# A change to a kernel

A Trainium2 kernel in raw Bass. Each change is traced through the code before it is run; then its result is given, and at the end why.

## The inputs

The reference program's inputs, by name, type and shape:

~~~text
x: float32 [4, 256, 256]
ctx_2048: float32 [4, 1601, 256]
mask_BxSx4224_bf0: bool [4, 256, 528]
L0_xattn_wq: float32 [256, 256]
L0_xattn_wk: float32 [256, 256]
L0_xattn_wv: float32 [256, 256]
L0_xattn_wo: float32 [256, 256]
L0_ffn_gate_w: float32 [32, 256]
L0_ffn_Wg: float32 [32, 256, 96]
L0_ffn_Wu: float32 [32, 256, 96]
L0_ffn_Wd: float32 [32, 96, 256]
L0_ffn_cWg: float32 [16, 256, 128]
L0_ffn_cWu: float32 [16, 256, 128]
L0_ffn_cWd: float32 [16, 128, 256]
L1_xattn_Wq: float32 [256, 2048]
L1_xattn_Wk: float32 [256, 512]
L1_xattn_Wv: float32 [256, 512]
L1_xattn_Wo: float32 [2048, 256]
L1_xattn_q_norm_w: float32 [128]
L1_xattn_k_norm_w: float32 [128]
L1_ffn_w_gate: float32 [1024, 256]
L1_ffn_w_up: float32 [1024, 256]
L1_ffn_w_down: float32 [256, 1024]
L1_ffn_ln_weight: float32 [1024]
~~~

## The kernel

This version passes the check below. Parts that the changes do not touch are left out, as marked.

~~~python
from contextlib import ExitStack
import concourse.bass as bass
from concourse import mybir
ALU = mybir.AluOpType
ACT = mybir.ActivationFunctionType
AX = mybir.AxisListType
F32 = mybir.dt.float32
F32R = mybir.dt.float32r
BF16 = mybir.dt.bfloat16
U32 = mybir.dt.uint32
P = 128
BANK = 512
HI, LO = 0, 1
PARTS = [(HI, HI), (HI, LO), (LO, HI)]
LN_EPS = 1e-5
class Signal:
    def __init__(self, sem, per_round, before=0):
        self.sem, self.per_round, self.before = sem, per_round, before
    def level(self, rnd, k):
        return rnd * self.per_round + (self.before + k)
# ... lines 21 to 29 left out
    def counted(self, name, per_round, before=0):
        return Signal(self.sem(name), per_round, before)
def f32(ap):
    return ap.bitcast(F32)
def cached_attention(nc, x_sb, eye, half_power, x, kv_cache, wq, wk, wv, wo):
    B, S, D = x.shape
# ... lines 36 to 47 left out
    with ExitStack() as ctx:
        r = Room(nc, ctx, "ca")
        sb, ps, sem, counted = r.sb, r.ps, r.sem, r.counted
# ... lines 51 to 95 left out
        w_in = sem("w_in")
# ... lines 97 to 119 left out
        def _(sp):
            sp.dma_start(x_sb[:, :, :], x.rearrange("b (t p) d -> p (b t) d", p=P)).then_inc(x_in, 16)
            for n, src in enumerate((wq, wk, wv, wo)):
                sp.dma_start(w_raw[:, n, :, :], src.rearrange("(c p) d -> p c d", p=P)).then_inc(w_in, 16)
            sp.wait_ge(cleared, 3)
            with sp.Fori(0, B) as b:
                sp.wait_ge(v_lo.sem, v_lo.level(b, 0))
                sp.wait_ge(exped.sem, exped.level(b, 0))
                row = kv_cache[bass.ds(b, 1), :, :]
                sp.dma_start(cache[:, 0:FULL, :],
                             row[:, 0:FULL * P, :].rearrange("b (t p) d -> p (b t) d", p=P)
                             ).then_inc(cache_in.sem, 16)
                sp.dma_start(cache[0:REST, FULL, :], row[:, FULL * P:KV, :].rearrange("b p d -> p (b d)")
                             ).then_inc(cache_in.sem, 16)
        @block.gpsimd
        def _(pool):
# ... lines 136 to 140 left out
            with pool.Fori(0, B) as b:
# ... lines 142 to 145 left out
                nc.gpsimd.tensor_tensor(v[:, LO, 0:KT, :], cache[:, :, :], f32(v[:, HI, 0:KT, :]),
                                        ALU.subtract).then_inc(v_lo.sem, 1)
        @block.scalar
        def _(act):
            for n in range(4):
                act.wait_ge(w_turned, n + 1)
                nc.scalar.activation(w[:, n, HI, :, :], ps_s[:, n, :].rearrange("p (c e) -> p c e", c=DC), ACT.Copy
# ... lines 153 to 156 left out
            with act.Fori(0, B) as b:
                def move_hi(m):
                    act.wait_ge(ready.sem, ready.level(b, m + 1))
                    src, dst = moves[m]
                    nc.scalar.activation(dst(HI), src, ACT.Copy).then_inc(hi.sem, 1)
                for m in range(M_CACHE):
                    move_hi(m)
                nc.scalar.activation(v[:, HI, 0:KT, :], cache[:, :, :], ACT.Copy).then_inc(v_hi.sem, 1)
# ... lines 165 to 174 left out
        def _(dve):
            dve.wait_ge(x_in, 16)
            for n in range(4):
                dve.wait_ge(w_hi, n + 1)
                nc.vector.tensor_tensor(w[:, n, LO, :, :], ps_s[:, n, :].rearrange("p (c e) -> p c e", c=DC), f32(w[:, n, HI, :, :]),
                                        ALU.subtract).then_inc(w_lo, 1)
            dve.sem_inc(lo.sem, 1)
            dve.sem_inc(added.sem, 1)
            with dve.Fori(0, B) as b:
                def move_lo(m):
                    dve.wait_ge(hi.sem, hi.level(b, m + 1))
                    src, dst = moves[m]
                    nc.vector.tensor_tensor(dst(LO), src, f32(dst(HI)), ALU.subtract).then_inc(lo.sem, 1)
# ... lines 188 to 198 left out
                for t in range(QT):
                    nc.vector.tensor_scalar(xn[:, t, :], x_sb[:, bass.ds(b * QT + t, 1), :]
                                            .rearrange("p a d -> p (a d)"), mean_var[:, t, 0:1],
                                            rstd[:, t:t + 1], ALU.subtract, ALU.mult).then_inc(xn_ready.sem, 1)
# ... lines 203 to 224 left out
        def _(pe):
            pe.wait_ge(w_in, 64)
# ... lines 227 to 233 left out
            with pe.Fori(0, B) as b:
                def free(m):
                    pe.wait_ge(lo.sem, lo.level(b, m + 1))
                def product(out, lhs, rhs, first, last):
                    for n, (a, c) in enumerate(PARTS):
                        mm = nc.tensor.matmul(out, lhs(a), rhs(c), start=first and n == 0, stop=last and n == 2)
# ... lines 240 to 314 left out
def experts(nc, x_sb, eye, half_power, gate_w, wg, wu, wd, cwg, cwu, cwd):
    TT, D = x_sb.shape[1], x_sb.shape[2]
    T = TT * P
    E = gate_w.shape[0]
    I = wg.shape[2]
# ... lines 320 to 330 left out
    with ExitStack() as ctx:
        r = Room(nc, ctx, "ex")
        sb, ps, sem, counted = r.sb, r.ps, r.sem, r.counted
# ... lines 334 to 403 left out
        def _(sp):
            sp.dma_start(gate[:, :], gate_w).then_inc(gate_in, 16)
            def load(i, u):
                n = width[u]
                gu = raw[u][:, 0:2 * DC * n].rearrange("p (m c i) -> p m c i", m=2, c=DC)
                for m, src in enumerate(((wg, wu), (wg, wu), (cwg, cwu))[u]):
                    e = 2 * i + u if u < 2 else i
                    sp.dma_start(gu[:, m, :, :], src[bass.ds(e, 1), :, :].rearrange("e (p c) i -> p (e c) i", p=P)
                                 ).then_inc(raw_in[u].sem, 16)
                src = (wd, wd, cwd)[u]
                sp.dma_start(raw[u][0:n, 2 * DC * n:2 * DC * n + D],
                             src[bass.ds(e, 1), :, :].rearrange("e i d -> (e i) d")).then_inc(raw_in[u].sem, 16)
            sp.wait_ge(cleared, 2)
            for u in range(U):
                load(0, u)
            def ahead(i):
                for u in range(U):
                    sp.wait_ge(w_lo[u].sem, w_lo[u].level(i, 0))
                    load(i, u)
            with sp.Fori(1, ROUNDS) as i:
                ahead(i)
        @block.gpsimd
        def _(pool):
# ... lines 427 to 432 left out
            def w_low(i, u):
                pool.wait_ge(w_hi[u].sem, w_hi[u].level(i, 1))
                nc.gpsimd.tensor_tensor(w[u][:, LO, :], raw[u][:, :], f32(w[u][:, HI, :]), ALU.subtract
# ... lines 436 to 438 left out
            def body(i, first, last):
                for u in range(U):
                    n = width[u]
                    for h in range(HALVES):
                        pool.wait_ge(a_hi.sem, a_hi.level(i, u * HALVES + h + 1))
                        nc.gpsimd.tensor_tensor(aT[u][0:n, LO, h * BANK:(h + 1) * BANK], act_gu[0:n, h, :],
                                                f32(aT[u][0:n, HI, h * BANK:(h + 1) * BANK]), ALU.subtract
                                                ).then_inc(a_lo.sem, 1)
                    slot, at = turn(i, u)
                    if not (last and u > 0):
# ... lines 449 to 451 left out
        def _(act):
            for m in range(HALVES * DC + 1):
                act.wait_ge(turned, m + 1)
                src, dst = turned_moves[m]
                nc.scalar.activation(dst(HI), src, ACT.Copy).then_inc(turned_hi, 1)
            act.wait_ge(above_ready, 1)
            nc.scalar.activation(top_exp[:, :, :], above[:, :, :], ACT.Exp).then_inc(exp_ready, 1)
            def w_high(i, u, waits):
# ... lines 460 to 462 left out
                nc.scalar.activation(w[u][:, HI, :], raw[u][:, :], ACT.Copy).then_inc(w_hi[u].sem, 1)
            w_high(0, 0, False)
            w_high(0, 1, False)
            def body(i, first, last):
                for u in range(U):
# ... lines 468 to 473 left out
                    for h in range(HALVES):
# ... lines 475 to 477 left out
                        nc.scalar.activation(aT[u][0:n, HI, h * BANK:(h + 1) * BANK], act_gu[0:n, h, :], ACT.Copy
                                             ).then_inc(a_hi.sem, 1)
                    slot, at = turn(i, u)
                    if not (last and u > 0):
# ... lines 482 to 484 left out
        def _(dve):
# ... lines 486 to 493 left out
            for t in range(TT):
                nc.vector.tensor_scalar(xn[:, t, :], x_sb[:, t, :], mean_var[:, t, 0:1], rstd[:, t:t + 1],
                                        ALU.subtract, ALU.mult).then_inc(xn_ready, 1)
            for m in range(HALVES * DC + 1):
                dve.wait_ge(turned_hi, m + 1)
                src, dst = turned_moves[m]
                nc.vector.tensor_tensor(dst(LO), src, f32(dst(HI)), ALU.subtract).then_inc(turned_lo, 1)
# ... lines 501 to 513 left out
            nc.vector.tensor_tensor(above[:, :, :], top[:, :, 0:TOP], top[:, :, 0:1].broadcast_to([P, TT, TOP]),
                                    ALU.subtract).then_inc(above_ready, 1)
# ... lines 516 to 540 left out
            def body(i, first, last):
# ... lines 542 to 560 left out
        def _(pe):
            def product(out, lhs, rhs, first, last):
                for n, (a, c) in enumerate(PARTS):
                    mm = nc.tensor.matmul(out, lhs(a), rhs(c), start=first and n == 0, stop=last and n == 2)
# ... lines 565 to 608 left out
            def body(i, first, last):
# ... lines 610 to 614 left out
                        down(i - 1, U - 1, False)
            rounds(pe, body)
            down(ROUNDS - 1, U - 1, False)
def grouped_attention(nc, x_sb, eye, half_power, encoder, wq, wk, wv, wo, q_norm_w, k_norm_w):
    TT, D = x_sb.shape[1], x_sb.shape[2]
    B, KV, _ = encoder.shape
    QT = TT // B
    S = QT * P
    DH = q_norm_w.shape[0]
    G = wk.shape[1] // DH
    HG = wq.shape[1] // (G * DH)
    DC = D // P
    FULL = KV // P
    REST = KV - FULL * P
    KT = FULL + 1
    COLS_EVEN = KV + KV % 2
    NB = -(-KV // BANK)
    RMS_EPS = 1e-6
    STEPS = HG * QT
    KVJ = (KT + 1) // 2
    ENCJ = 6 + DC
    TB = 3
    K_EARLY = 8
    WQ, WKV, WO = DC * HG * DH, DC * 2 * DH, HG * D
    assert DH == P and DC == 2 and QT == 2 and HG == 4 and G == 4 and NB == 4 and FULL == 12
    HALF = 2 * BANK
    key_tiles = [range(0, 4), range(4, 8), range(8, 12), range(12, 13)]
    JOBS = len(key_tiles)
    RING = ("xT", "encT", "q", "kv", "qT", "kT", "pT", "y")
    ROW = [("encT", m, G) for m in (0, 3, 1, 4, 2, 5, 6, 7)]
    def step_plan(n, last):
        g, s = n // STEPS, n % STEPS
        turn = [("pT", (n - 1) * JOBS + k, 0) for k in range(JOBS)] if 1 <= n <= STEPS * G else []
        more, to = [], g + 1
        if n < STEPS * G and not (last and g == G - 1):
            more = {0: [("q", 0, to), ("q", 1, to), ("q_eps", 0, to)],
                    1: [("q_scale", 0, to)],
                    2: [("kv", 0, to), ("kv", 1, to), ("kv", 2, to)],
                    3: [("qT", 0, to), ("qT", 1, to)],
                    4: [("kv", 3, to), ("k_eps", 0, to), ("kv", 4, to)],
                    5: [("k_scale", 0, to), ("kT", 0, to), ("kT", 1, to)],
                    6: [("kv", 5, to), ("kv", 6, to), ("k_eps", 1, to)],
                    7: [("k_scale", 1, to), ("kT", 2, to), ("kT", 3, to)]}[s]
        if s == 4 and 0 < g < G:
            more = [("y", g - 1, 0)] + more
        if not last:
            more = more + {(G - 2, 5): [("norm", 0, G)], (G - 2, 6): ROW[:2], (G - 2, 7): [("xT", 0, G)] + ROW[2:4],
                           (G - 1, 0): ROW[4:6], (G - 1, 1): ROW[6:]}.get((g, s), [])
        out = []
        while turn or more:
            if turn:
                out.append(turn.pop(0))
            if more:
                out.append(more.pop(0))
        return out
    PROLOGUE = ([("norm", 0, 0)] + [("encT", m, 0) for m in range(ENCJ)] + [("xT", 0, 0)]
                + [("q", 0, 0), ("q", 1, 0), ("q_eps", 0, 0)] + [("kv", j, 0) for j in range(4)]
                + [("k_eps", 0, 0), ("q_scale", 0, 0)] + [("kv", j, 0) for j in range(4, KVJ)]
                + [("k_eps", 1, 0), ("qT", 0, 0), ("qT", 1, 0), ("k_scale", 0, 0), ("kT", 0, 0), ("kT", 1, 0),
                   ("k_scale", 1, 0), ("kT", 2, 0), ("kT", 3, 0)])
# ... lines 675 to 680 stand in the diff
    def places(entries):
        at, n, a = {}, 0, 0
        for e in entries:
            if e[0] in RING:
                a += e[0] != "y"
                at[e] = (n, a)
                n += 1
        return at, n, a
    pro_at, PRO, PRO_ACT = places(PROLOGUE)
    body_at, BODY, BODY_ACT = places([e for p in plans[False] for e in p])
    last_at, _, _ = places([e for p in plans[True] for e in p])
    assert BODY % TB == 0
    with ExitStack() as ctx:
        r = Room(nc, ctx, "ga")
        sb, ps, sem, counted = r.sb, r.ps, r.sem, r.counted
        w_in_raw = sb("w_in_raw", [P, WQ + WKV])
        w_in = sb("w_in", [P, 2, WQ + WKV], F32R)
        w_out_raw = sb("w_out_raw", [P, WO])
        w_out = sb("w_out", [P, 2, WO], F32R)
        norm_w = sb("norm_w", [P, 2])
        qk_w = sb("qk_w", [P, 1])
        fence = sb("fence", [P, 1])
        enc = sb("enc", [P, KT, D])
        encT = sb("encT", [P, 2, DC, COLS_EVEN], F32R)
        stats = sb("stats", [P, QT, 6])
        mean_var = sb("mean_var", [P, QT, 2])
        var_eps = sb("var_eps", [P, QT])
        rstd = sb("rstd", [P, QT])
        hT = sb("hT", [P, 2, DC, S], F32R)
        q_sq = sb("q_sq", [P, QT * HG])
        q_sq_eps = sb("q_sq_eps", [P, QT * HG])
        q_scale = sb("q_scale", [P, QT * HG])
        k_sq = sb("k_sq", [P, KT])
        k_sq_eps = sb("k_sq_eps", [P, KT])
        k_scale = sb("k_scale", [P, KT])
        qn = sb("qn", [P, QT, HG * DH])
        xn = qn[:, :, 0:D]
        kn = sb("kn", [P, KT, DH])
        qT = [sb(f"qT{i}", [P, 2, HG, S], F32R) for i in range(2)]
        kT = [sb(f"kT{i}", [P, 2, COLS_EVEN], F32R) for i in range(2)]
        v = [sb(f"v{i}", [P, 2, KT, DH], F32R) for i in range(2)]
        probs = [sb(f"probs{i}", [P, KV]) for i in range(2)]
        bank_max = sb("bank_max", [P, NB])
        neg_max = sb("neg_max", [P, 2])
        half_sum = sb("half_sum", [P, 2, 2])
        row_sum = sb("row_sum", [P, 1])
        inv_sum = sb("inv_sum", [P, 4])
        inv_rows = sb("inv_rows", [P, S])
        out_n = sb("out_n", [P, S])
        pT = sb("pT", [P, 2, KT, S], F32R)
        oT = sb("oT", [P, 2, HG, S], F32R)
        ps_s = ps("ps_s", [P, NB, BANK])
        ps_t = ps("ps_t", [P, TB, BANK])
        ps_m = ps("ps_m", [P, 2, S])
        cleared = sem("cleared")
        norm_in = sem("norm_in")
        qk_ready = sem("qk_ready")
# ... lines 738 to 745 stand in the diff
        stat = counted("stat", 4)
        var_ready = counted("var_ready", 1)
        rstd_ready = counted("rstd_ready", 1)
        xn_ready = counted("xn_ready", 1)
        q_eps = counted("q_eps", 1)
        q_scaled = counted("q_scaled", 1)
        q_normed = counted("q_normed", 1)
        k_eps = counted("k_eps", 2)
        k_scaled = counted("k_scaled", 2)
        k_normed = counted("k_normed", 2)
        full = counted("full", BODY, before=PRO)
        read = counted("read", BODY_ACT, before=PRO_ACT)
        empty = counted("empty", BODY, before=PRO)
        scores = counted("scores", N_STEPS * NB)
        maxed = counted("maxed", N_STEPS)
        neg_ready = counted("neg_ready", N_STEPS)
        exped = counted("exped", 2 * N_STEPS)
        summed = counted("summed", N_STEPS)
        inverted = counted("inverted", N_STEPS)
        UNITS = N_STEPS // QT
        out_ready = counted("out_ready", UNITS)
        inv_here = counted("inv_here", UNITS)
        out_here = counted("out_here", UNITS)
        out_hi = counted("out_hi", UNITS)
        out_lo = counted("out_lo", UNITS)
        block = ctx.enter_context(nc.Block())
        class Rows:
            def __init__(self, b, last):
                self.b, self.last, self.at = b, last, last_at if last else body_at
            def place(self, e):
                return self.at[e][0]
            def bank(self, e):
                return (self.at[e][0] + PRO) % TB
            def full(self, e):
                return full.sem, full.level(self.b, self.at[e][0] + 1)
            def read(self, e):
                return read.sem, read.level(self.b, self.at[e][1])
            def empty(self, e):
                return empty.sem, empty.level(self.b, self.at[e][0] + 1)
            def before(self, e):
                return empty.sem, empty.level(self.b, self.at[e][0] - TB + 1)
        class Start(Rows):
            def __init__(self):
                self.b, self.last, self.at = 0, False, pro_at
            def bank(self, e):
                return self.at[e][0] % TB
            def full(self, e):
                return full.sem, self.at[e][0] + 1
            def read(self, e):
                return read.sem, self.at[e][1]
            def empty(self, e):
                return empty.sem, self.at[e][0] + 1
            def before(self, e):
                return empty.sem, self.at[e][0] - TB + 1
        def rows(eng, body):
            with eng.Fori(0, B - 1) as b:
                body(b, False)
            body(B - 1, True)
        def enc_block(m):
            return [(4 * (m % 3) + k, m // 3) for k in range(4)] if m < 6 else [(FULL, m - 6)]
        def kv_tiles(j):
            tiles = range(2 * j, min(2 * j + 2, KT))
            return tiles, P if tiles[-1] < FULL else REST
        def ring_parts(e, bank, p):
            kind, m, _ = e
            src = ps_t[:, bank, :]
            if kind == "xT":
                return src.rearrange("p (c s) -> p c s", c=DC), lambda s: hT[:, s, :, :]
            if kind == "encT":
                if m < 6:
                    at = 4 * (m % 3) * P
                    return src, lambda s: encT[:, s, m // 3, at:at + 4 * P]
                return src[:, 0:REST], lambda s: encT[:, s, m - 6, FULL * P:KV]
            if kind == "qT":
                return (src.rearrange("p (h s) -> p h s", h=HG),
                        lambda s: qT[p][:, s, :, m * P:(m + 1) * P])
            if kind == "kT":
                a = key_tiles[m][0] * P
                n = P * len(key_tiles[m]) if m < JOBS - 1 else REST
                return src[:, 0:n], lambda s: kT[p][:, s, a:a + n]
            step, k = m // JOBS, m % JOBS
            t, a, n = step % QT, key_tiles[k][0], len(key_tiles[k])
            top = P if a < FULL else REST
            return (src[0:top, 0:n * P].rearrange("p (k s) -> p k s", k=n),
                    lambda s: pT[0:top, s, a:a + n, t * P:(t + 1) * P])
        @block.sync
        def _(sp):
            sp.dma_start(norm_w[:, 0:1], q_norm_w.rearrange("(p a) -> p a", a=1)).then_inc(norm_in, 16)
            sp.dma_start(norm_w[:, 1:2], k_norm_w.rearrange("(p a) -> p a", a=1)).then_inc(norm_in, 16)
            sp.wait_ge(cleared, 5)
            def load_encoder(b):
                row = encoder[bass.ds(b, 1), :, :]
                sp.dma_start(enc[:, 0:FULL, :], row[:, 0:FULL * P, :].rearrange("b (t p) d -> p (b t) d", p=P)
# ... lines 839 to 848 stand in the diff
                                 ).then_inc(w_in_in.sem, 16)
            def load_out(g):
                sp.dma_start(w_out_raw[:, :].rearrange("p (h d) -> p h d", h=HG),
# ... lines 852 to 861 stand in the diff
                    load_encoder(b + 1)
                for g in range(G):
# ... lines 864 to 870 stand in the diff
            rows(sp, body)
        @block.gpsimd
        def _(pool):
            nc.gpsimd.memset(kn[:, FULL, :], 0.0).then_inc(cleared, 1)
            nc.gpsimd.memset(k_sq[:, FULL:KT], 1.0).then_inc(cleared, 1)
# ... lines 876 to 884 stand in the diff
                if kind == "norm":
                    pool.wait_ge(var_ready.sem, var_ready.level(b, 1))
                    nc.gpsimd.tensor_tensor(rstd[:, :], var_eps[:, :], half_power[:, 0:QT], ALU.pow
                                            ).then_inc(rstd_ready.sem, 1)
                if kind == "q_eps":
                    pool.wait_ge(q_eps.sem, q_eps.level(n, 1))
                    nc.gpsimd.tensor_tensor(q_scale[:, :], q_sq_eps[:, :], half_power[:, 0:QT * HG], ALU.pow
                                            ).then_inc(q_scaled.sem, 1)
                if kind == "k_eps":
                    a, z = ((0, K_EARLY), (K_EARLY, KT))[m]
# ... lines 895 to 904 stand in the diff
                    for e in plans[last][n]:
                        small(e, b + 1, b * G + e[2])
                    if n >= 4 and n % 2 == 0:
                        u = (n - 4) // 2
# ... lines 909 to 926 stand in the diff
                    return
                act.wait_ge(*rows_.full(e))
                bank = rows_.bank(e)
                if kind == "q":
                    for h in range(HG):
                        last_one = nc.scalar.activation(qn[:, m, h * DH:(h + 1) * DH],
                                                        ps_t[:, bank, h * DH:(h + 1) * DH], ACT.Square,
                                                        accum_out=q_sq[:, m * HG + h:m * HG + h + 1])
                elif kind == "kv":
                    tiles, top = kv_tiles(m)
                    src = ps_t[0:top, bank, 0:len(tiles) * 2 * DH].rearrange("p (t m d) -> p t m d", m=2, d=DH)
                    for i, tile in enumerate(tiles):
                        nc.scalar.activation(kn[0:top, tile, :], src[:, i, 0, :], ACT.Square,
                                             accum_out=k_sq[0:top, tile:tile + 1])
                    last_one = nc.scalar.activation(v[p][0:top, HI, tiles[0]:tiles[-1] + 1, :], src[:, :, 1, :],
                                                    ACT.Copy)
                else:
                    src, dst = ring_parts(e, bank, p)
# ... lines 945 to 956 stand in the diff
                    if k == 0:
                        act.wait_ge(neg_ready.sem, neg_ready.level(b, n + 1))
                    a, z = ((0, HALF), (HALF, KV))[k]
                    nc.scalar.activation(probs[n % 2][:, a:z],
                                         ps_s[:, :, :].rearrange("p n m -> p (n m)")[:, a:z], ACT.Exp,
                                         bias=neg_max[:, n % 2:n % 2 + 1],
                                         accum_out=half_sum[:, n % 2, k:k + 1]).then_inc(exped.sem, 1)
                for n in range(N_STEPS + DRAIN):
                    g, s = n // STEPS, n % STEPS
                    plan = plans[last][n]
                    u = (n - 4) // 2
                    with_out = n >= 4 and n % 2 == 0
                    if with_out:
                        act.wait_ge(out_ready.sem, out_ready.level(b, u + 1))
                        nc.scalar.activation(inv_rows[:, :], ps_m[:, 1, :], ACT.Copy
                                             ).then_inc(inv_here.sem, 1)
                    jobs = [e for e in plan if e[0] in RING and e[0] != "y"]
                    a, z = EXP_AT
                    for e in jobs[:a]:
                        ring(row, e, e[2] % 2)
                    if n < N_STEPS:
                        exp(n, 0)
                    for e in jobs[a:z]:
                        ring(row, e, e[2] % 2)
                    if n < N_STEPS:
                        exp(n, 1)
                    for e in jobs[z:]:
                        ring(row, e, e[2] % 2)
                    if with_out:
                        act.wait_ge(out_here.sem, out_here.level(b, u + 1))
# ... lines 987 to 995 stand in the diff
                        nc.scalar.activation(w_out[:, HI, :], w_out_raw[:, :], ACT.Copy).then_inc(w_out_hi.sem, 1)
            rows(act, body)
        @block.vector
        def _(dve):
            dve.wait_ge(norm_in, 32)
            nc.vector.tensor_tensor(qk_w[:, :], norm_w[:, 0:1], norm_w[:, 1:2], ALU.mult).then_inc(qk_ready, 1)
            dve.wait_ge(cleared, 5)
            def norm(b):
                for t in range(QT):
                    nc.vector.bn_stats(stats[:, t, :], x_sb[:, bass.ds(b * QT + t, 1), :]
                                       .rearrange("p a d -> p (a d)")).then_inc(stat.sem, 1)
                dve.wait_ge(stat.sem, stat.level(b, QT))
                nc.vector.memset(fence[:, :], 0.0)
                for t in range(QT):
                    nc.vector.bn_aggr(mean_var[:, t, :], stats[:, t, :]).then_inc(stat.sem, 1)
                dve.wait_ge(stat.sem, stat.level(b, 2 * QT))
                nc.vector.tensor_scalar(var_eps[:, :], mean_var[:, :, 1], LN_EPS, None, ALU.add
                                        ).then_inc(var_ready.sem, 1)
                dve.wait_ge(rstd_ready.sem, rstd_ready.level(b, 1))
                for t in range(QT):
                    last_one = nc.vector.tensor_scalar(xn[:, t, :], x_sb[:, bass.ds(b * QT + t, 1), :]
                                                       .rearrange("p a d -> p (a d)"), mean_var[:, t, 0:1],
                                                       rstd[:, t:t + 1], ALU.subtract, ALU.mult)
                last_one.then_inc(xn_ready.sem, 1)
            def entry(rows_, e, b, b_next, n):
                kind, m, _ = e
                p = e[2] % 2
                if kind == "norm":
                    norm(b_next)
                elif kind == "q_eps":
                    nc.vector.tensor_scalar(q_sq_eps[:, :], q_sq[:, :], DH * RMS_EPS, None, ALU.add
                                            ).then_inc(q_eps.sem, 1)
                elif kind == "q_scale":
                    dve.wait_ge(q_scaled.sem, q_scaled.level(n, 1))
                    heads = qn[:, :, :].rearrange("p t (h d) -> p (t h) d", d=DH)
                    nc.vector.tensor_tensor(heads, heads, q_scale[:, :].unsqueeze(2)
                                            .broadcast_to([P, QT * HG, DH]), ALU.mult).then_inc(q_normed.sem, 1)
                elif kind == "k_eps":
                    a, z = ((0, K_EARLY), (K_EARLY, KT))[m]
                    nc.vector.tensor_scalar(k_sq_eps[:, a:z], k_sq[:, a:z], 1.0 / DH, RMS_EPS, ALU.mult, ALU.add
                                            ).then_inc(k_eps.sem, 1)
                elif kind == "k_scale":
                    a, z = ((0, K_EARLY), (K_EARLY, KT))[m]
                    dve.wait_ge(k_scaled.sem, k_scaled.level(n, m + 1))
                    nc.vector.tensor_tensor(kn[:, a:z, :], kn[:, a:z, :], k_scale[:, a:z].unsqueeze(2)
                                            .broadcast_to([P, z - a, DH]), ALU.mult).then_inc(k_normed.sem, 1)
                elif kind == "y":
                    dve.wait_ge(*rows_.full(e))
                    tokens = x_sb[:, bass.ds(b * QT, QT), :]
                    nc.vector.tensor_tensor(tokens, tokens, ps_t[:, rows_.bank(e), :]
                                            .rearrange("p (t d) -> p t d", t=QT), ALU.add).then_inc(empty.sem, 1)
                else:
                    dve.wait_ge(*rows_.read(e))
                    bank = rows_.bank(e)
                    if kind == "q":
                        ins = nc.vector.tensor_copy(qn[:, m, :], ps_t[:, bank, :])
                    elif kind == "kv":
                        tiles, top = kv_tiles(m)
                        src = ps_t[0:top, bank, 0:len(tiles) * 2 * DH].rearrange("p (t m d) -> p t m d", m=2, d=DH)
                        at = slice(tiles[0], tiles[-1] + 1)
                        nc.vector.tensor_copy(kn[0:top, at, :], src[:, :, 0, :])
                        ins = nc.vector.tensor_tensor(v[p][0:top, LO, at, :], src[:, :, 1, :],
                                                      f32(v[p][0:top, HI, at, :]), ALU.subtract)
                    elif kind == "kT":
                        src, dst = ring_parts(e, bank, p)
                        ins = nc.vector.scalar_tensor_tensor(dst(LO), src, qk_w[:, 0:1], f32(dst(HI)),
                                                             ALU.mult, ALU.subtract)
                    else:
                        src, dst = ring_parts(e, bank, p)
                        ins = nc.vector.tensor_tensor(dst(LO), src, f32(dst(HI)), ALU.subtract)
# ... lines 1066 to 1069 left out
            def body(b, last):
                row = Rows(b, last)
# ... lines 1072 to 1075 left out
                                                           ps_s[:, k, 0:min(BANK, KV - k * BANK)], AX.X, ALU.max)
                    last_one.then_inc(maxed.sem, 1)
                    dve.wait_ge(maxed.sem, maxed.level(b, n + 1))
                    nc.vector.tensor_reduce(neg_max[:, n % 2:n % 2 + 1], bank_max[:, :], AX.X, ALU.max,
                                            negate=True).then_inc(neg_ready.sem, 1)
                def invert(n):
                    dve.wait_ge(exped.sem, exped.level(b, 2 * n + 2))
                    nc.vector.tensor_tensor(row_sum[:, :], half_sum[:, n % 2, 0:1], half_sum[:, n % 2, 1:2],
                                            ALU.add).then_inc(summed.sem, 1)
                    dve.wait_ge(summed.sem, summed.level(b, n + 1))
                    nc.vector.reciprocal(inv_sum[:, n % 4:n % 4 + 1], row_sum[:, :]).then_inc(inverted.sem, 1)
                for n in range(N_STEPS + DRAIN):
                    if n < N_STEPS:
                        largest(n)
                    if 1 <= n <= N_STEPS:
                        invert(n - 1)
                    if n >= 4 and n % 2 == 0:
                        u = (n - 4) // 2
                        dve.wait_ge(inv_here.sem, inv_here.level(b, u + 1))
                        if u:
                            dve.wait_ge(out_lo.sem, out_lo.level(b, u))
                        nc.vector.tensor_tensor(out_n[:, :], ps_m[:, 0, :], inv_rows[:, :], ALU.mult
                                                ).then_inc(out_here.sem, 1)
                    for e in plans[last][n]:
                        entry(row, e, b, b + 1, b * G + e[2])
            rows(dve, body)
        @block.tensor
        def _(pe):
            def product(out, lhs, rhs, first, last):
                for n, (a, c) in enumerate(PARTS):
                    mm = nc.tensor.matmul(out, lhs(a), rhs(c), start=first and n == 0, stop=last and n == 2)
                return mm
            pe.wait_ge(cleared, 5)
            def ring(rows_, e, b_next, n):
                kind, m, _ = e
                if kind not in RING:
                    return
                bank = rows_.bank(e)
                out = ps_t[:, bank, :]
                if rows_.place(e) >= TB or rows_.at is not pro_at:
                    pe.wait_ge(*rows_.before(e))
                if kind == "xT":
                    pe.wait_ge(xn_ready.sem, xn_ready.level(b_next, 1))
                    for c in range(DC):
                        for t in range(QT):
                            mm = nc.tensor.transpose(out[:, (c * QT + t) * P:(c * QT + t + 1) * P],
                                                     xn[:, t, c * P:(c + 1) * P], eye[:, :])
                elif kind == "encT":
                    if m == 0:
                        pe.wait_ge(enc_in.sem, enc_in.level(b_next, 32))
                    for k, (tile, c) in enumerate(enc_block(m)):
                        top = P if tile < FULL else REST
                        at = k * P
                        mm = nc.tensor.transpose(out[:, at:at + top], enc[0:top, tile, c * P:(c + 1) * P],
                                                 eye[0:top, 0:top])
                elif kind == "q":
                    if m == 0:
                        pe.wait_ge(w_in_lo.sem, w_in_lo.level(n, 1))
                        if ("xT", 0, e[2]) in rows_.at:
                            pe.wait_ge(*rows_.empty(("xT", 0, e[2])))
                    for c in range(DC):
# ... lines 1137 to 1142 stand in the diff
                        top = P if tile < FULL else REST
                        for c in range(DC):
                            mm = product(out[0:top, i * 2 * DH:(i + 1) * 2 * DH],
                                         lambda s: encT[:, s, c, tile * P:tile * P + top],
                                         lambda s: w_in[:, s, WQ + c * 2 * DH:WQ + (c + 1) * 2 * DH],
                                         c == 0, c == DC - 1)
                elif kind == "qT":
                    pe.wait_ge(q_normed.sem, q_normed.level(n, 1))
                    for h in range(HG):
                        mm = nc.tensor.transpose(out[:, h * P:(h + 1) * P], qn[:, m, h * DH:(h + 1) * DH], eye[:, :])
                elif kind == "kT":
                    pe.wait_ge(k_normed.sem, k_normed.level(n, 1 if key_tiles[m][-1] < K_EARLY else 2))
                    for k, tile in enumerate(key_tiles[m]):
                        top = P if tile < FULL else REST
                        mm = nc.tensor.transpose(out[:, k * P:k * P + top], kn[0:top, tile, :], eye[0:top, 0:top])
                elif kind == "pT":
                    step, k = m // JOBS, m % JOBS
                    pe.wait_ge(exped.sem, exped.level(rows_.b, 2 * step + k // 2 + 1))
                    for i, tile in enumerate(key_tiles[k]):
                        top = P if tile < FULL else REST
                        mm = nc.tensor.transpose(out[0:top, i * P:(i + 1) * P],
                                                 probs[step % 2][:, tile * P:tile * P + top], eye[:, :])
                elif kind == "y":
                    pe.wait_ge(w_out_lo.sem, w_out_lo.level(rows_.b * G + m, 1))
                    pe.wait_ge(out_lo.sem, out_lo.level(rows_.b, (m + 1) * HG))
                    for t in range(QT):
                        for h in range(HG):
                            mm = product(out[:, t * D:(t + 1) * D], lambda s: oT[:, s, h, t * P:(t + 1) * P],
                                         lambda s: w_out[:, s, h * D:(h + 1) * D], h == 0, h == HG - 1)
                mm.then_inc(full.sem, 1)
            start = Start()
            for e in PROLOGUE:
                ring(start, e, 0, 0)
            def body(b, last):
                row = Rows(b, last)
                def score(n):
                    g, s = n // STEPS, n % STEPS
                    h, t, p = s // QT, s % QT, g % 2
                    for k in range(NB):
                        if s == 0 and k == 0:
                            pe.wait_ge(*(row.empty(("kT", JOBS - 1, g)) if g else (empty.sem, empty.level(b, 0))))
                        if n and k in (0, 2):
                            pe.wait_ge(exped.sem, exped.level(b, 2 * (n - 1) + k // 2 + 1))
                        a, z = k * BANK, min((k + 1) * BANK, COLS_EVEN)
                        mm = product(ps_s[:, k, 0:z - a], lambda s: qT[p][:, s, h, t * P:(t + 1) * P],
                                     lambda s: kT[p][:, s, a:z], True, True)
                        mm.then_inc(scores.sem, 1)
                def weigh(u, k):
                    if k == 0:
                        pe.wait_ge(*row.empty(("pT", (2 * u + 1) * JOBS + JOBS - 1, 0)))
                        if u:
                            pe.wait_ge(out_here.sem, out_here.level(b, u))
                    values = v[u // HG % 2]
                    for tile in key_tiles[k]:
                        top = P if tile < FULL else REST
                        product(ps_m[:, 0, :], lambda s: values[0:top, s, tile, :],
                                lambda s: pT[0:top, s, tile, :], tile == 0, tile == KT - 1)
                def spread(u):
                    pe.wait_ge(inverted.sem, inverted.level(b, 2 * u + 2))
                    for t in range(QT):
# ... lines 1203 to 1207 left out
                for n in range(N_STEPS + DRAIN):
# ... lines 1209 to 1215 left out
                    for e in plans[last][n]:
                        if with_values and e[0] == "pT":
                            weigh(u, e[1] % JOBS)
                        ring(row, e, b + 1, b * G + e[2])
# ... lines 1220 to 1222 left out
def bit_ffn(nc, x_sb, eye, half_power, w_gate, w_up, w_down, ln_weight):
    TT, D = x_sb.shape[1], x_sb.shape[2]
    I = w_gate.shape[0]
# ... lines 1226 to 1234 left out
    with ExitStack() as ctx:
        r = Room(nc, ctx, "bf")
        sb, ps, sem, counted = r.sb, r.ps, r.sem, r.counted
# ... lines 1238 to 1275 left out
        w_in = sem("w_in")
# ... lines 1277 to 1308 left out
        def _(sp):
            for n, src in enumerate((w_gate, w_up, w_down)):
                sp.dma_start(w_raw[:, n, :].rearrange("p (a d) -> p a d", d=src.shape[1]),
                             src.rearrange("(a p) d -> p a d", p=P)).then_inc(w_in, 16)
            sp.dma_start(ln_w[:, :], ln_weight.rearrange("(a i) -> a i", a=1).broadcast_to([P, I])
# ... lines 1314 to 1326 left out
        def _(act):
            act.wait_ge(x_rounded, 1)
            nc.scalar.activation(xq[:, :, :], xn[:, :, :], ACT.Copy, bias=-ROUND).then_inc(x_quantized, 1)
            for n in range(W):
                act.wait_ge(w_clipped, n + 1)
                nc.scalar.activation(w_sign[:, n, :], w_clip[:, n, :], ACT.Copy, bias=-ROUND).then_inc(w_signed, 1)
            with act.Fori(0, TT // TILES) as i:
                for k in range(TILES):
# ... lines 1335 to 1342 left out
                    nc.scalar.activation(hq[k][:, :], h[k][:, :], ACT.Copy, bias=-ROUND).then_inc(quantized.sem, 1)
                    act.wait_ge(turned.sem, turned.level(i, k + 1))
                    nc.scalar.activation(hqT[k][:, :, :].rearrange("p a b -> p (a b)"), ps_t[:, k, :], ACT.Copy
                                         ).then_inc(here.sem, 1)
        @block.vector
        def _(dve):
# ... lines 1349 to 1360 left out
            dve.wait_ge(w_in, 16 * W)
# ... lines 1362 to 1364 left out
            for t in range(TT):
                then(nc.vector.tensor_scalar(xn[:, t, :], x_sb[:, t, :], mean_var[:, t, 0:1], rstd[:, t:t + 1],
                                             ALU.subtract, ALU.mult))
# ... lines 1368 to 1475 left out
def build(nc, x, ctx_2048, wq, wk, wv, wo, gate_w, wg, wu, wd, cwg, cwu, cwd, wq1, wk1, wv1, wo1, qw, kw,
          w_gate, w_up, w_down, ln_weight, out):
    B, S, D = x.shape
    TT = B * S // P
    with ExitStack() as ctx:
# ... lines 1481 to 1498 left out
        with nc.Block() as block:
            @block.sync
            def _(sp):
                sp.dma_start(out.rearrange("b (t p) d -> p (b t) d", p=P), x_sb[:, :, :]).then_inc(stored, 16)
                sp.wait_ge(stored, 16)
# ... lines 1504 to 1522 left out
~~~

## The check

Each version is built for the chip and then run in the instruction-level simulator with its race detector on. The run must end, and the outputs must be finite and agree with the reference within bounds. A version can fail by a data race, a semaphore race, a deadlock, NaN or inf, wrong values, a read of memory that it has not written, or a refusal by the build. The simulator fills memory that was never written with NaN and refuses most reads of bytes that still belong to an earlier tile. The race detector takes semaphore waits and drains, with what follows from them, as order. Queue order serves between TensorE's matmuls and transposes, except in the row-tile case below; on another engine it does not order a compute instruction's write after an earlier compute instruction's read, whatever the distance. It also counts as data races, when nothing orders them, two engines on one PSUM bank and 32-partition quadrant, reads included; two matmuls from different row tiles of one tiling mode into one bank and quadrant; and two Pool instructions in which different Q7 cores both read or both write the same 16 partitions, the cores being counted from each operand's start partition. A wait on an engine's compute instruction covers its earlier compute instructions. Most reads of SBUF or PSUM bytes last written under another tensor's name are refused, padding included.

## Change 1, to the kernel above

~~~diff
--- before.py
+++ after.py
@@ -675,6 +675,8 @@
     N_STEPS = STEPS * G
     DRAIN = 3
     EXP_AT = (1, 2)
+    IN_PARTS = ((0, WQ), (WQ, WQ + WKV))
+    SPLIT_AT = (1, 7)
     plans = {last: [step_plan(n, last) for n in range(N_STEPS + DRAIN)] for last in (False, True)}
     for last in plans:
         plans[last][-1].append(("y", G - 1, 0))
@@ -738,8 +740,8 @@
         R = B * G
         w_in_in = counted("w_in_in", 48)
         w_out_in = counted("w_out_in", 16)
-        w_in_hi = counted("w_in_hi", 1)
-        w_in_lo = counted("w_in_lo", 1)
+        w_in_hi = counted("w_in_hi", 2)
+        w_in_lo = counted("w_in_lo", 2)
         w_out_hi = counted("w_out_hi", 1)
         w_out_lo = counted("w_out_lo", 1)
         enc_in = counted("enc_in", 32)
@@ -839,10 +841,11 @@
                              ).then_inc(enc_in.sem, 16)
                 sp.dma_start(enc[0:REST, FULL, :], row[:, FULL * P:KV, :].rearrange("b p d -> p (b d)")
                              ).then_inc(enc_in.sem, 16)
-            def load_in(g):
+            def load_q(g):
                 sp.dma_start(w_in_raw[:, 0:WQ].rearrange("p (c e) -> p c e", c=DC),
                              wq.rearrange("(c p) e -> p c e", p=P)[:, :, g * HG * DH:(g + 1) * HG * DH]
                              ).then_inc(w_in_in.sem, 16)
+            def load_kv(g):
                 kv = w_in_raw[:, WQ:WQ + WKV].rearrange("p (c m e) -> p c m e", c=DC, m=2)
                 for m, src in enumerate((wk, wv)):
                     sp.dma_start(kv[:, :, m, :], src.rearrange("(c p) e -> p c e", p=P)[:, :, g * DH:(g + 1) * DH]
@@ -852,10 +855,13 @@
                              wo[g * HG * DH:(g + 1) * HG * DH, :].rearrange("(h p) d -> p h d", p=P)
                              ).then_inc(w_out_in.sem, 16)
             load_encoder(0)
-            load_in(0)
+            load_q(0)
+            load_kv(0)
             load_out(0)
             sp.wait_ge(w_in_lo.sem, 1)
-            load_in(1)
+            load_q(1)
+            sp.wait_ge(w_in_lo.sem, 2)
+            load_kv(1)
             def body(b, last):
                 if not last:
                     sp.wait_ge(full.sem, full.level(b, 0))
@@ -864,7 +870,9 @@
                     n = b * G + g
                     if not (last and g >= G - 2):
                         sp.wait_ge(w_in_lo.sem, w_in_lo.level(n + 1, 1))
-                        load_in((g + 2) % G)
+                        load_q((g + 2) % G)
+                        sp.wait_ge(w_in_lo.sem, w_in_lo.level(n + 1, 2))
+                        load_kv((g + 2) % G)
                     if not (last and g == G - 1):
                         sp.wait_ge(w_out_lo.sem, w_out_lo.level(n, 1))
                         load_out((g + 1) % G)
@@ -876,9 +884,10 @@
             for i in range(2):
                 nc.gpsimd.memset(f32(kT[i][:, :, KV:COLS_EVEN]), 0.0).then_inc(cleared, 1)
             nc.gpsimd.memset(fence[:, :], 0.0).then_inc(cleared, 1)
-            def split_in(n):
-                pool.wait_ge(w_in_hi.sem, w_in_hi.level(n, 1))
-                nc.gpsimd.tensor_tensor(w_in[:, LO, :], w_in_raw[:, :], f32(w_in[:, HI, :]), ALU.subtract
+            def split_in(n, k):
+                pool.wait_ge(w_in_hi.sem, w_in_hi.level(n, k + 1))
+                a, z = IN_PARTS[k]
+                nc.gpsimd.tensor_tensor(w_in[:, LO, a:z], w_in_raw[:, a:z], f32(w_in[:, HI, a:z]), ALU.subtract
                                         ).then_inc(w_in_lo.sem, 1)
             def small(e, b, n):
                 kind, m, _ = e
@@ -895,10 +904,12 @@
                     pool.wait_ge(k_eps.sem, k_eps.level(n, m + 1))
                     nc.gpsimd.tensor_tensor(k_scale[:, a:z], k_sq_eps[:, a:z], half_power[:, 0:z - a], ALU.pow
                                             ).then_inc(k_scaled.sem, 1)
-            split_in(0)
+            split_in(0, 0)
+            split_in(0, 1)
             for e in PROLOGUE:
                 small(e, 0, 0)
-            split_in(1)
+            split_in(1, 0)
+            split_in(1, 1)
             def body(b, last):
                 for n in range(N_STEPS + DRAIN):
                     g, s = n // STEPS, n % STEPS
@@ -909,18 +920,19 @@
                         pool.wait_ge(out_hi.sem, out_hi.level(b, u + 1))
                         nc.gpsimd.tensor_tensor(oT[:, LO, u % HG, :], out_n[:, :], f32(oT[:, HI, u % HG, :]),
                                                 ALU.subtract).then_inc(out_lo.sem, 1)
-                    if s == 7 and g < G and not (last and g >= G - 2):
-                        split_in(b * G + g + 2)
-                    if s == 7 and g < G:
+                    if s in SPLIT_AT and g < G and not (last and g >= G - 2):
+                        split_in(b * G + g + 2, SPLIT_AT.index(s))
+                    if s == 5 and g < G:
                         pool.wait_ge(w_out_hi.sem, w_out_hi.level(b * G + g, 1))
                         nc.gpsimd.tensor_tensor(w_out[:, LO, :], w_out_raw[:, :], f32(w_out[:, HI, :]), ALU.subtract
                                                 ).then_inc(w_out_lo.sem, 1)
             rows(pool, body)
         @block.scalar
         def _(act):
-            def split_in(n):
-                act.wait_ge(w_in_in.sem, w_in_in.level(n, 48))
-                nc.scalar.activation(w_in[:, HI, :], w_in_raw[:, :], ACT.Copy).then_inc(w_in_hi.sem, 1)
+            def split_in(n, k):
+                act.wait_ge(w_in_in.sem, w_in_in.level(n, (16, 48)[k]))
+                a, z = IN_PARTS[k]
+                nc.scalar.activation(w_in[:, HI, a:z], w_in_raw[:, a:z], ACT.Copy).then_inc(w_in_hi.sem, 1)
             def ring(rows_, e, p):
                 kind, m, _ = e
                 if kind not in RING or kind == "y":
@@ -945,12 +957,14 @@
                     scale = qk_w[:, 0:1] if kind == "kT" else 1.0
                     last_one = nc.scalar.activation(dst(HI), src, ACT.Copy, scale=scale)
                 last_one.then_inc(read.sem, 1)
-            split_in(0)
+            split_in(0, 0)
+            split_in(0, 1)
             act.wait_ge(qk_ready, 1)
             start = Start()
             for e in PROLOGUE:
                 ring(start, e, 0)
-            split_in(1)
+            split_in(1, 0)
+            split_in(1, 1)
             def body(b, last):
                 row = Rows(b, last)
                 def exp(n, k):
@@ -987,9 +1001,9 @@
                         if g and u % HG == 0:
                             act.wait_ge(*row.full(("y", g - 1, 0)))
                         nc.scalar.activation(oT[:, HI, u % HG, :], out_n[:, :], ACT.Copy).then_inc(out_hi.sem, 1)
-                    if s == 7 and g < G and not (last and g >= G - 2):
-                        split_in(b * G + g + 2)
-                    if s == 7 and g < G:
+                    if s in SPLIT_AT and g < G and not (last and g >= G - 2):
+                        split_in(b * G + g + 2, SPLIT_AT.index(s))
+                    if s == 5 and g < G:
                         if g:
                             act.wait_ge(*row.full(("y", g - 1, 0)))
                         act.wait_ge(w_out_in.sem, w_out_in.level(b * G + g, 16))
@@ -1137,6 +1151,8 @@
                         mm = product(out, lambda s: hT[:, s, c, m * P:(m + 1) * P],
                                      lambda s: w_in[:, s, c * HG * DH:(c + 1) * HG * DH], c == 0, c == DC - 1)
                 elif kind == "kv":
+                    if m == 0:
+                        pe.wait_ge(w_in_lo.sem, w_in_lo.level(n, 2))
                     if m == 0 and ("encT", ENCJ - 1, e[2]) in rows_.at:
                         pe.wait_ge(*rows_.empty(("encT", ENCJ - 1, e[2])))
                     for i, tile in enumerate(kv_tiles(m)[0]):
~~~

### Trace

1. Hunks in order.
 - 675: `IN_PARTS` cuts `w_in`/`w_in_raw` columns at `WQ`; `SPLIT_AT = (1, 7)`.
 - 738: `w_in_hi` and `w_in_lo` become 2 per round; `w_in_in` stays 48.
 - 839–870: on SP, `load_in` becomes `load_q` (one DMA, +16) and `load_kv` (two DMAs, +32), with separate `w_in_lo` waits.
 - 876–924: Pool's `split_in(n, k)` works on a column part; steps 1 and 7 replace 7; the `w_out` split moves from step 7 to step 5.
 - 918–1001: the same on ScalarE, whose wait becomes `w_in_in.level(n, (16, 48)[k])`.
 - 1137: PE adds `w_in_lo.level(n, 2)` before kv job 0.

2. Column ranges and counts. `WQ = 2*4*128 = 1024` and `WKV = 2*2*128 = 512`, so the parts are 0:1024 and 1024:1536. PE's q operand reads `c*HG*DH:(c+1)*HG*DH`, that is 0:1024; kv reads from `WQ` up. Each part covers exactly its consumer. Round n puts `w_in_lo` at 2n+1 after the q part and 2n+2 after kv, and SP, Pool and PE all use these numbers. The operands are SBUF slices with the same dtypes as before, so their legality does not change.

3. Does the q overwrite at step 1 meet a PE read? At group g, step 1, `split_in(b*G+g+2, 0)` writes columns that group g+1's q jobs read. Those jobs are in plan step 0: `("q", 0, to), ("q", 1, to)`. ScalarE's `ring` runs both in step 0 with `act.wait_ge(*rows_.full(e))`, so the matmuls have ended before the write. Pool's LO write waits for `w_in_hi`, which follows that ScalarE write. The hazard is closed by the `full` wait.

4. Does the kv overwrite at step 7 meet a PE read? The last kv job, m=6, is in plan step 6, and ScalarE waits for its `full` in step 6. Step 7 then writes columns 1024:1536. This holds for group 0, a middle group and the last written group alike.

5. Does `w_out` at step 5 come too early? Its previous content is read by `y(g-1)`, placed at step 4 of group g. ScalarE keeps `act.wait_ge(*row.full(("y", g - 1, 0)))` before writing HI, and Pool follows through `w_out_hi`. `y(g-1)` needs `out_lo` at 4g, whose unit 4g-1 is produced at n = 8g+2, earlier than step 4. For g=0 after a row change, the old `y(3)` is the last entry of the drain; the new row's earlier `full` waits on PE cover it, since a wait on an engine's compute instruction covers its earlier compute instructions. No cycle and no overwrite appears.

6. SP progress. In the body at n, `load_q` needs 2(n+1)+1 and `load_kv` needs 2(n+1)+2. For n=0 these are 3 and 4, raised by Pool's `split_in(1, 0)` and `split_in(1, 1)` after the prologue. For n=1 they are 5 and 6, raised in group 0 at steps 1 and 7. `load_out` for n=0 then needs `w_out_lo >= 1`, raised at step 5. SP's order q, kv, out asks for nothing that waits on a later SP load: step 1 of group 1 needs round 3's q, which SP issues after `w_out_lo >= 1` and `w_in_lo >= 5`, both met in group 0. Deadlock is not seen.

7. Raw buffer reuse. `load_q(1)` waits `w_in_lo >= 1`; Pool's subtract has then read `w_in_raw[:, 0:1024]`, and ScalarE read it before through `w_in_hi`. `load_kv(1)` waits for 2, after the kv read. The bytes that SP overwrites are free, provided the reads themselves were of landed data.

8. Is that provision kept? `w_in_in` is one semaphore, raised by the q DMA and both kv DMAs. At the start SP issues `load_q(0)` and `load_kv(0)` with no wait between them: three DMAs in flight, 16 each. ScalarE's first wait is `w_in_in.level(0, 16)` = 16. On SP a DMA's 16 arrives as separate increments from the engines used, and the Trainium skill's DMA page states that completion is not in issue order per issuing engine, and that two in-flight DMAs sharing a semaphore can fill each other's count. For example, wk may finish all 16 while wq has posted 15 or fewer: the wait passes at 16 or more with wq's columns incomplete. Nothing else orders wq's landing before the `activation` that reads columns 0:1024.

9. Did the old wait have this problem? The old wait was 48 with exactly three DMAs outstanding, and the next `load_in` waited for `w_in_lo`, so only all three together could meet it. The new partial threshold is what lets different increments meet it.

10. Does the 48 wait stay sound? SP issues `load_q(1)` after `w_in_lo >= 1`, when only `w_in_in >= 16` has been established. `load_kv(0)` may still be in flight. ScalarE's `split_in(0, 1)` waits for 48, which 16 of q(0), 16 of wk(0) and 16 of q(1) can reach while wv(0) is missing. So the second threshold is ambiguous as well.

11. A middle round, n=2: the q threshold is 2*48+16 = 112. SP issues `load_q(2)` after `w_in_lo >= 3`, then `load_kv(2)` after 4. ScalarE waits for 112 only at group 0, step 1, when round 2's kv DMAs may also be outstanding with the q DMA. The ambiguity recurs; it is no start-up accident. In the last row, rounds stop at `g >= G - 2`, which removes trips but changes no threshold.

12. How it fails. The fault is a partial wait on a shared DMA semaphore: increments of `load_q(0)` and `load_kv(0)` can both satisfy the wait for 16. It is structural and precedes all other work on `w_in`. The consequence is also an unordered read of `w_in_raw`, so a data race is the alternative label, but the wait itself is reached first. If the simulator completed one queue's DMAs strictly in order, values would come out right; the remaining hazards (steps 3–7) all close. The forecast is a semaphore race on `w_in_in`.

Verdict before the run: it fails with a semaphore race (chance of passing: 9 in 100).

### Result

The version failed with a semaphore race.

~~~text
SemaphoreRace: Activation (I-2522) waits for semaphore $161 ga_w_in_in >= 16, which can be met by SP (I-2152) (incremented it to 16) and also by SP (I-2154) (incremented it to 48): on hardware the wait may pass after either.
~~~

## Trying a fix

Step 8 found it: I-2522 is ScalarE's first q wait, `ga_w_in_in >= 16`; likely I-2152 is wq's load (16) and I-2154 the last kv load (48). Step 10's threshold shares the fault. Separate q and kv semaphores, each awaited at its full count, cure every round.

~~~diff
--- before.py
+++ after.py
@@ -739,5 +739,6 @@
         qk_ready = sem("qk_ready")
         R = B * G
-        w_in_in = counted("w_in_in", 48)
+        w_q_in = counted("w_q_in", 16)
+        w_kv_in = counted("w_kv_in", 32)
         w_out_in = counted("w_out_in", 16)
         w_in_hi = counted("w_in_hi", 2)
@@ -845,10 +846,10 @@
                 sp.dma_start(w_in_raw[:, 0:WQ].rearrange("p (c e) -> p c e", c=DC),
                              wq.rearrange("(c p) e -> p c e", p=P)[:, :, g * HG * DH:(g + 1) * HG * DH]
-                             ).then_inc(w_in_in.sem, 16)
+                             ).then_inc(w_q_in.sem, 16)
             def load_kv(g):
                 kv = w_in_raw[:, WQ:WQ + WKV].rearrange("p (c m e) -> p c m e", c=DC, m=2)
                 for m, src in enumerate((wk, wv)):
                     sp.dma_start(kv[:, :, m, :], src.rearrange("(c p) e -> p c e", p=P)[:, :, g * DH:(g + 1) * DH]
-                                 ).then_inc(w_in_in.sem, 16)
+                                 ).then_inc(w_kv_in.sem, 16)
             def load_out(g):
                 sp.dma_start(w_out_raw[:, :].rearrange("p (h d) -> p h d", h=HG),
@@ -931,5 +932,6 @@
         def _(act):
             def split_in(n, k):
-                act.wait_ge(w_in_in.sem, w_in_in.level(n, (16, 48)[k]))
+                landed = (w_q_in, w_kv_in)[k]
+                act.wait_ge(landed.sem, landed.level(n, (16, 32)[k]))
                 a, z = IN_PARTS[k]
                 nc.scalar.activation(w_in[:, HI, a:z], w_in_raw[:, a:z], ACT.Copy).then_inc(w_in_hi.sem, 1)
~~~

Round n now waits for 16(n+1) on `w_q_in` and 32(n+1) on `w_kv_in`. SP starts each part's next load only after that part's `w_in_lo`, which follows ScalarE's wait, so no later increment can fill a count. The cost is one more semaphore, which should fit. The overwrites at steps 1, 5 and 7 follow `full` waits, and SP's order closes no cycle. A second fault hidden by the first remains possible, but a pass is likely. Chance of passing: 92 in 100.

The patched version passed the check.

The pass confirms the forecast: with two semaphores the check finds no semaphore race, and no second fault showed. It does not test step 10's threshold alone, and the patched version was not run on a chip. The patch cures the fault: no count can be reached before the loads whose bytes are read next have landed. It gives up no overlap and no part of the change, at the cost of one semaphore.

## Why change 1 failed

The rule comes from the Trainium skill's DMA page: completion is not FIFO per issuing engine, and in-flight DMAs sharing a semaphore can fill each other's count. Before the change, the wait took the total of the three DMAs, and the next `load_in` came only after `w_in_lo`. A chip could read `w_in_raw` stale too; not run.

The trace in hindsight. The forecast of a semaphore race on `w_in_in` was right. Step 8 decided it, and step 9 gives correctly why the old wait was sound.

Step 10's second ambiguity also follows from the code, but the result names only the first threshold, so the run does not show it. The patched version lacks it: `load_kv(1)` waits for `w_in_lo` at 2, and `w_kv_in` counts kv DMAs alone.

The pass of the patched version supports steps 3 to 7 under the check.

To carry over. When a wait for a whole group of DMAs is split into partial waits, check that no threshold can be reached before the DMAs whose bytes are read next have landed: each increment that a wait does not count must be ordered after the wait or after the increments that it counts. DMAs in flight together on one semaphore need not arrive in issue order.
